# Reordering the start-up of the first layer: ACT-computed statistics for the first two row tiles, an early Sqrt on ACT, and a new interleaving of the transpose, support, split and quantise steps on all engines

A Trainium2 kernel in raw Bass, reviewed for correctness before it was run.

## The reference

~~~python
import numpy as np
import jax
import jax.numpy as jnp
def _softmax(x, axis=-1):
    return jax.nn.softmax(x, axis=axis)
def _gelu(x):
    return jax.nn.gelu(x, approximate=True)
def _silu(x):
    return jax.nn.silu(x)
def _sigmoid(x):
    return jax.nn.sigmoid(x)
def _layernorm(x, axis=-1, eps=1e-05):
    m = jnp.mean(x, axis=axis, keepdims=True)
    v = jnp.var(x, axis=axis, keepdims=True)
    return (x - m) / jnp.sqrt(v + eps)
def _scatter_add(tgt, idx, src, axis=0):
    return tgt.at[idx].add(src)
def _segment_sum(src, seg, n):
    return jax.ops.segment_sum(src, seg, n)
kernel_name = 'mk_adj_preln_d2_adj_r2_83f32d'
def setup_inputs(seed: int=0):
    np.random.seed(seed)
    _w = jnp.asarray
    def _rec_inputs():
        import jax
        import jax.numpy as jnp
        _gk = jax.random.key(seed)
        x = 0.5 + 0.2887 * jax.random.normal(jax.random.fold_in(_gk, 1), (2048, 512), jnp.float32)
        _a = jax.random.bernoulli(jax.random.fold_in(_gk, 2), 0.000976562, (2048, 2048))
        _a = jnp.logical_or(_a, jnp.eye(2048, dtype=bool))
        _af = _a.astype(jnp.float32)
        _af = _af * jax.random.uniform(jax.random.fold_in(_gk, 3), (2048, 2048), jnp.float32, 0.05, 1)
        adj = _af
        return (x, adj)
    x, adj = _rec_inputs()
    def _L0_gnn_setup():
        import jax, jax.numpy as jnp
        import numpy as np
        NBITS = 4
        N_NODES = 4096
        IN_F = 512
        OUT_F = 512
        def _act_quant(x, alpha, b):
            n = float(2 ** b - 1)
            xd = x / alpha
            xc = jnp.minimum(xd, 1.0)
            xq = jnp.round(xc * n) / n
            return xq * alpha
        def _weight_quant(w, alpha, b):
            n = float(2 ** b - 1)
            wd = w / alpha
            wc = jnp.clip(wd, -1.0, 1.0)
            wq = jnp.round(jnp.abs(wc) * n) / n * jnp.sign(wc)
            return wq * alpha
        key = jax.random.key(seed)
        k1, k2, k3 = jax.random.split(key, 3)
        stdv = 1.0 / np.sqrt(OUT_F)
        inp = {'input': jax.random.uniform(k1, (N_NODES, IN_F), dtype=jnp.float32), 'adj': jax.random.uniform(k2, (N_NODES, N_NODES), dtype=jnp.float32), 'adj_scaling_factor': jnp.float32(2.0), 'weight': jax.random.uniform(k3, (IN_F, OUT_F), minval=-stdv, maxval=stdv, dtype=jnp.float32), 'wgt_alpha': jnp.float32(3.0), 'act_alpha': jnp.float32(1.0), 'act_alpha2': jnp.float32(1.0)}
        return inp
    _L0_gnn_all = _L0_gnn_setup()
    _L0_gnn_in = {k: v for k, v in _L0_gnn_all.items() if k in ('adj_scaling_factor', 'weight', 'wgt_alpha', 'act_alpha', 'act_alpha2')}
    del _L0_gnn_all
    def _L1_gnn_setup():
        import jax, jax.numpy as jnp
        import numpy as np
        N, H, E, HEADS = (1500, 512, 10000, 8)
        DK = H // HEADS
        key = jax.random.key(seed)
        k1, k2, k3, k4 = jax.random.split(key, 4)
        inst_feature = jax.random.normal(k1, (N, H), dtype=jnp.float32)
        rel_pair_index = jax.random.randint(k2, (E, 2), 0, N, dtype=jnp.int64)
        agg = jnp.zeros((N, N), dtype=jnp.float32)
        agg = agg.at[rel_pair_index[:, 0], rel_pair_index[:, 1]].set(1.0)
        agg = agg.at[jnp.arange(N), jnp.arange(N)].set(1.0)
        std = float(np.sqrt(2.0 / (H + DK)))
        Wq = jax.random.normal(k3, (H, H), dtype=jnp.float32) * std
        Wk = jax.random.normal(k4, (H, H), dtype=jnp.float32) * std
        bq = jnp.zeros((H,), dtype=jnp.float32)
        bk = jnp.zeros((H,), dtype=jnp.float32)
        return {'inst_feature': inst_feature, 'aggregator_matrix': agg, 'rel_pair_index': rel_pair_index, 'Wq': Wq, 'bq': bq, 'Wk': Wk, 'bk': bk}
    _L1_gnn_all = _L1_gnn_setup()
    _L1_gnn_in = {k: v for k, v in _L1_gnn_all.items() if k in ('rel_pair_index', 'Wq', 'bq', 'Wk', 'bk')}
    del _L1_gnn_all
    return {'x': x, 'adj': adj, 'L0_gnn_adj_scaling_factor': _L0_gnn_in['adj_scaling_factor'], 'L0_gnn_weight': _L0_gnn_in['weight'], 'L0_gnn_wgt_alpha': _L0_gnn_in['wgt_alpha'], 'L0_gnn_act_alpha': _L0_gnn_in['act_alpha'], 'L0_gnn_act_alpha2': _L0_gnn_in['act_alpha2'], 'L1_gnn_rel_pair_index': _L1_gnn_in['rel_pair_index'], 'L1_gnn_Wq': _L1_gnn_in['Wq'], 'L1_gnn_bq': _L1_gnn_in['bq'], 'L1_gnn_Wk': _L1_gnn_in['Wk'], 'L1_gnn_bk': _L1_gnn_in['bk']}
def reference(x, adj, L0_gnn_adj_scaling_factor, L0_gnn_weight, L0_gnn_wgt_alpha, L0_gnn_act_alpha, L0_gnn_act_alpha2, L1_gnn_rel_pair_index, L1_gnn_Wq, L1_gnn_bq, L1_gnn_Wk, L1_gnn_bk):
    import jax
    import jax.numpy as jnp
    def _L0_gnn_ref(input, adj, adj_scaling_factor, weight, wgt_alpha, act_alpha, act_alpha2):
        import jax, jax.numpy as jnp
        import numpy as np
        NBITS = 4
        N_NODES = 4096
        IN_F = 512
        OUT_F = 512
        def _act_quant(x, alpha, b):
            n = float(2 ** b - 1)
            xd = x / alpha
            xc = jnp.minimum(xd, 1.0)
            xq = jnp.round(xc * n) / n
            return xq * alpha
        def _weight_quant(w, alpha, b):
            n = float(2 ** b - 1)
            wd = w / alpha
            wc = jnp.clip(wd, -1.0, 1.0)
            wq = jnp.round(jnp.abs(wc) * n) / n * jnp.sign(wc)
            return wq * alpha
        bit = NBITS
        wb = bit - 1
        mean = jax.lax.stop_gradient(jnp.mean(weight))
        std = jax.lax.stop_gradient(jnp.std(weight, ddof=1))
        w_norm = (weight - mean) / std
        weight_q = _weight_quant(w_norm, wgt_alpha, wb)
        x = _act_quant(input, act_alpha, bit)
        wgt_delta = wgt_alpha / (2 ** (bit - 1) - 1)
        act_delta = act_alpha / (2 ** bit - 1)
        support = jnp.matmul(x / act_delta, weight_q / wgt_delta)
        support = support * act_delta * wgt_delta
        support = jax.nn.relu(support)
        support_q = _act_quant(support, act_alpha2, bit)
        support_delta = act_alpha2 / (2 ** bit - 1)
        output = jnp.matmul(adj / adj_scaling_factor, support_q / support_delta)
        return output * adj_scaling_factor * support_delta
    def _L1_gnn_ref(inst_feature, aggregator_matrix, rel_pair_index, Wq, bq, Wk, bk):
        import jax, jax.numpy as jnp
        import numpy as np
        N, H, E, HEADS = (1500, 512, 10000, 8)
        DK = H // HEADS
        n = inst_feature.shape[0]
        sub = rel_pair_index[:, 0]
        obj = rel_pair_index[:, 1]
        q = (inst_feature[sub] @ Wq.T + bq).reshape(-1, HEADS, DK)
        k = (inst_feature[obj] @ Wk.T + bk).reshape(-1, HEADS, DK)
        att = ((q * k).sum(-1) / np.sqrt(DK)).T.astype(inst_feature.dtype)
        scores = jnp.zeros((HEADS, n, n), dtype=inst_feature.dtype)
        scores = scores.at[:, sub, obj].set(att)
        mask = (1.0 - aggregator_matrix).astype(bool)
        scores = jnp.where(mask[None], -jnp.inf, scores)
        di = jnp.arange(n)
        scores = scores.at[:, di, di].set(1e-07)
        attn = jax.nn.softmax(scores, axis=2)
        aggregator_factor = attn.sum(axis=0) / HEADS
        return aggregator_factor @ inst_feature
    h = jnp.maximum(_layernorm(x, axis=-1), 0.0)
    x = x + _L0_gnn_ref(h, adj, L0_gnn_adj_scaling_factor, L0_gnn_weight, L0_gnn_wgt_alpha, L0_gnn_act_alpha, L0_gnn_act_alpha2)
    h = jnp.maximum(_layernorm(x, axis=-1), 0.0)
    x = x + _L1_gnn_ref(h, adj, L1_gnn_rel_pair_index, L1_gnn_Wq, L1_gnn_bq, L1_gnn_Wk, L1_gnn_bk)
    return x
_drawn_inputs = setup_inputs
def setup_inputs(seed=0):
    import zlib
    import numpy as np
    out = dict(_drawn_inputs(seed))
    spreads = {'L1_gnn_bq': (0.0, 0.1), 'L1_gnn_bk': (0.0, 0.1)}
    factors = {}
    for name, (base, spread) in spreads.items():
        noise = np.random.default_rng([zlib.crc32(name.encode()), seed]).standard_normal(out[name].shape)
        drawn = base * np.exp(spread * noise) if base else spread * noise
        out[name] = jnp.asarray(drawn.astype(out[name].dtype))
    for name, factor in factors.items():
        out[name] = (out[name] * factor).astype(out[name].dtype)
    return out
~~~

## The kernel before

This version passed the check below.

Parts that the change does not touch are left out, as marked.

~~~python
from contextlib import ExitStack
import concourse.bass as bass
from concourse import mybir
ALU = mybir.AluOpType
ACT = mybir.ActivationFunctionType
AX_X = mybir.AxisListType.X
F32 = mybir.dt.float32
F32R = mybir.dt.float32r
BF16 = mybir.dt.bfloat16
U8 = mybir.dt.uint8
I16 = mybir.dt.int16
I32 = mybir.dt.int32
P = 128
EPS = 1e-5
ACT_LEVELS = 15.0
WGT_LEVELS = 7.0
BELOW_ONE = 1.0 - 2.0**-24
S_SCALE, S_WA, S_AA, S_AA2 = range(4)
C_RSC, C_RWA, C_RAA, C_RAA2, C_QIN, C_SUP0, C_SUP, C_OUT0, C_OUT, C_W = range(10)
W_MEAN, W_D, W_SQ, W_VAR, W_INV, W_ROOT, W_SCALE, W_BIAS = range(8)
def gnn_kernel(nc, x, adj, adj_t, weight, scalars, pairs, wq_t, bq, wk_t, bk, is_pair, out):
    N, D = x.shape
    T = N // P
    KD = D // P
    GT = 4
    G = T // GT
    CHUNK = T * P
    PIECE = CHUNK // 4
    NE = pairs.shape[0]
    EP = next(p for p in range(P, 0, -1) if NE % p == 0)
    EC = NE // EP
    HEADS = 8
    DK = D // HEADS
    LAG = 2
    WARM_SUMS, WARM_FIRST, WARM_T, WARM_S = 14, 14, (12, 4), (0, 12)
    RAW = 7
    PARTS = 3
    RING = 4
    ctx = ExitStack()
    with ctx:
        def sb(name, shape, dt):
            return ctx.enter_context(nc.sbuf_tensor(name, shape, dt))
        def ps(name, shape, dt):
            return ctx.enter_context(nc.psum_tensor(name, shape, dt))
        def align(at):
            return (at + 31) // 32 * 32
        def over(name, shape, dt, at):
            return nc.alloc_sbuf_tensor_at(name, shape, dt, offset=at)
        def sem(name):
            return ctx.enter_context(nc.semaphore(name))
        x_sb = sb("x_sb", [P, T, D], F32)
        sup_at = align(nc.sbuf_base)
        sup = sb("sup", [P, T, D], F32R)
# ... lines 54 to 65 left out
        z_sup = sb("z_sup", [P, 2, D], I16)
        junk = sb("junk", [P, CHUNK], U8)
        ident = sb("ident", [P, P], BF16)
        ones = sb("ones", [P, P], F32)
        sc = sb("sc", [P, 4], F32)
        cn = sb("cn", [P, 10], F32)
        below = sb("below", [P, 1], F32)
        screen = sb("screen", [P, T], F32)
        ones_row = sb("ones_row", [P, 2], F32)
        flag = sb("flag", [P, 1], I32)
        w_st = sb("w_st", [P, KD, 6], F32)
        w_half = sb("w_half", [P, 2], F32)
        w_mv = sb("w_mv", [P, 2], F32)
        w_sm = sb("w_sm", [P, 8], F32)
        x0s = sb("x0s", [P, 2], F32)
        st = sb("st", [P, T + 1, 6], F32)
        mv = sb("mv", [P, T, 2], F32)
        ve = sb("ve", [P, T], F32)
        rv = sb("rv", [P, T], F32)
        rs = sb("rs", [P, T], F32)
        nt = sb("nt", [P, T], F32)
        nm = sb("nm", [P, T], F32)
        row = 4 * N
        kT = over("kT", [P, KD, N], F32, sup_at)
        qT = over("qT", [P, KD, N], F32, parts_at)
        wqT_sb = over("wqT_sb", [P, KD, D], F32, parts_at + 4 * row)
        wkT_sb = over("wkT_sb", [P, KD, D], F32, parts_at + 5 * row)
# ... lines 93 to 108 left out
        psT_i = [acc[4][:, :].bitcast(I16)[:, 0:D], acc[5][:, :].bitcast(I16)[:, 0:D]]
        first_ln = [(0, 1), (1, 1)] + [(t, 2) for t in range(2, T, 2)]
        second_ln = [(0, GT)] + [(t, 1) for t in range(GT, T)]
        FIRST = len(first_ln)
        x_loads = [(0, 1), (1, 1), (2, 2)] + [(g * GT, GT) for g in range(1, G)]
        x_in = [sem(f"x_in{n}") for n in range(len(x_loads))]
        w_in = [sem(f"w_in{k}") for k in range(KD)]
        sc_in = sem("sc_in")
        adj_in = [sem(f"adj_in{b}") for b in range(RAW)]
        const_ready = sem("const_ready")
        ident_zero = sem("ident_zero")
        dve_chain = sem("dve_chain")
        pool_chain = sem("pool_chain")
        w_sum = sem("w_sum")
        w_tot = sem("w_tot")
        w_var = sem("w_var")
        w_sd = sem("w_sd")
        w_scale = sem("w_scale")
        w_bias = sem("w_bias")
        w_rounded = sem("w_rounded")
        wq_ready = sem("wq_ready")
        consts_ready = sem("consts_ready")
        x0_summed = sem("x0_summed")
        x0_squared = sem("x0_squared")
        x0_var = sem("x0_var")
        var_ready = sem("var_ready")
        nm_ready = sem("nm_ready")
        inverse_ready = sem("inverse_ready")
        root_ready = sem("root_ready")
        r_ready = sem("r_ready")
        relu_ready = sem("relu_ready")
        hq_ready = sem("hq_ready")
        hqT_in_psum = sem("hqT_in_psum")
        hqT_ready = sem("hqT_ready")
        sup_in_psum = sem("sup_in_psum")
        z_ready = sem("z_ready")
        sup_ready = sem("sup_ready")
# ... lines 146 to 206 left out
        last_halves = [(acc[(T - 1) % 8], halves[0]), (acc[(T - 3) % 8], halves[1])]
        def first_no(t):
            return next(n + 1 for n, (a, m) in enumerate(first_ln) if a <= t < a + m)
        def second_no(t):
            return FIRST + next(n + 1 for n, (a, m) in enumerate(second_ln) if a <= t < a + m)
        block = ctx.enter_context(nc.Block())
        def general(eng):
            eng.wait_ge(flag_ready, 1)
            return eng.If(eng.value_load(flag[0:1, 0:1]) > 0)
        def one_ahead(eng, *sems):
            for s, step in sems:
                eng.sem_inc(s, step)
        @block.sync
        def _(sp):
            def load_x(n):
                a, m = x_loads[n]
                sp.dma_start(x_sb[:, a:a + m, :],
                             x[a * P:(a + m) * P, :].rearrange("(t p) d -> p t d", p=P)).then_inc(x_in[n], 16)
            def load_w(k):
                sp.dma_start(w_sb[:, k, :], weight[k * P:(k + 1) * P, :]).then_inc(w_in[k], 16)
            def load_adj(k):
                if k >= RAW:
                    wait_lo(sp, k - RAW)
                    sp.wait_ge(screened, k - RAW + 1)
                sp.dma_start(raw[:, k % RAW, :], adj_t[k]).then_inc(adj_in[k % RAW], 16)
            def store(t):
                for n, cols in enumerate([slice(0, D)] if t < T - 1 else halves):
                    if t < T - 1:
                        sp.wait_ge(out_ready, t + 1)
                    else:
                        sp.wait_ge(last_out_ready, n + 1)
                    sp.dma_start(out[t * P:(t + 1) * P, cols], ring[:, t % RING, cols]).then_inc(out_stored[t % RING], 16)
            load_x(0)
            for k in range(KD):
                load_w(k)
            load_x(1)
            load_x(2)
            load_adj(0)
            load_x(3)
            load_adj(1)
            load_x(4)
            load_adj(2)
            load_x(5)
            for k in range(3, RAW):
                load_adj(k)
            nxt = RAW
            for s in range(GT, T):
                upto = min(T, RAW + 2 * (s - GT + 1))
                while nxt < upto:
                    load_adj(nxt)
                    nxt += 1
                for t in (range(GT) if s == GT else [s - 1]):
                    store(t)
            sp.wait_ge(flag_ready, 1)
# ... lines 261 to 284 left out
        def _(act):
            def split_piece(p):
                k, q = p // 4, p % 4
                if q == 0:
                    act.wait_ge(adj_in[k % RAW], 16 * (k // RAW + 1))
                    wait_part_free(act, k)
                cols = slice(q * PIECE, (q + 1) * PIECE)
                nc.scalar.activation(hi[:, k % PARTS, cols], raw[:, k % RAW, cols], ACT.Copy).then_inc(hi_piece, 1)
            def split_hi(k):
                act.wait_ge(adj_in[k % RAW], 16 * (k // RAW + 1))
                wait_part_free(act, k)
                nc.scalar.activation(hi[:, k % PARTS, :], raw[:, k % RAW, :], ACT.Copy).then_inc(hi_ready, 1)
            def root(n, a, m):
                act.wait_ge(inverse_ready, n)
                nc.scalar.activation(rs[:, a:a + m], rv[:, a:a + m], ACT.Sqrt).then_inc(root_ready, 1)
            def screen_ones(k):
                act.wait_ge(adj_in[k % RAW], 16 * (k // RAW + 1))
                if k:
                    act.wait_ge(screened, k)
                nc.scalar.activation(junk[:, :], raw[:, k % RAW, :], ACT.Relu, bias=below[:, :],
                                     accum_out=screen[:, k:k + 1]).then_inc(screened, 1)
            def relu1(j):
                act.wait_ge(nm_ready, first_no(j))
                if j >= RING:
                    act.wait_ge(hq_ready, j - RING + 1)
                nc.scalar.activation(ring[:, j % RING, :], x_sb[:, j, :], ACT.Relu,
                                     bias=nm[:, j:j + 1]).then_inc(relu_ready, 1)
            def copy_T(j):
                act.wait_ge(hqT_in_psum, j + 1)
                if j >= 2:
                    act.wait_ge(sup_in_psum, j - 1)
                nc.scalar.activation(h_qT[:, j % 2, :], psT_i[j % 2], ACT.Copy).then_inc(hqT_ready, 1)
            def relu_sup(j):
                act.wait_ge(sup_in_psum, j + 1)
                if j >= 2:
                    act.wait_ge(sup_ready, j - 1)
                nc.scalar.activation(z_sup[:, j % 2, :], ps_S[j % 2][:, :], ACT.Relu,
                                     scale=cn[:, C_SUP:C_SUP + 1]).then_inc(z_ready, 1)
            def relu2(t):
                act.wait_ge(nm_ready, second_no(t))
                if t >= RING:
                    act.wait_ge(out_stored[t % RING], 16 * (t // RING))
                nc.scalar.activation(ring[:, t % RING, :], x_sb[:, t, :], ACT.Relu,
                                     bias=nm[:, t:t + 1]).then_inc(yp_ready, 1)
            def round_w(k):
                nc.scalar.activation(w_i[:, k, :], w_sb[:, k, :], ACT.Identity, bias=ws(W_BIAS),
                                     scale=ws(W_SCALE)).then_inc(w_rounded, 1)
            act.dma_start(sc[:, :], scalars.partition_broadcast(P)).then_inc(sc_in, 16)
            act.wait_ge(x_in[0], 16)
            nc.scalar.activation(junk[:, 0:D], x_sb[:, 0, :], ACT.Copy, accum_out=x0s[:, 0:1]).then_inc(x0_summed, 1)
            act.wait_ge(nm_ready, 1)
            nc.scalar.activation(junk[:, 0:D], x_sb[:, 0, :], ACT.Square, bias=nm[:, 0:1],
                                 accum_out=x0s[:, 1:2]).then_inc(x0_squared, 1)
            relu1(0)
            root(1, *first_ln[0])
            act.wait_ge(w_var, 1)
            W = D * D
            nc.scalar.activation(ws(W_ROOT), ws(W_INV), ACT.Sqrt, scale=-(W - 1.0) / W).then_inc(w_sd, 1)
            root(2, *first_ln[1])
            relu1(1)
            act.wait_ge(w_bias, 1)
            round_w(2)
            for j in range(T + LAG):
                if j < T:
                    copy_T(j)
                if j == 0:
                    round_w(3)
                if j % 2 == 0 and j + 2 < T:
                    n = first_no(j + 2)
                    root(n, *first_ln[n - 1])
                if j + 2 < T:
                    relu1(j + 2)
                if 1 <= j <= T:
                    relu_sup(j - 1)
                if j < T - 2:
                    split_piece(j)
                elif j <= T:
                    split_piece(2 * j - T + 2)
                    split_piece(2 * j - T + 3)
                if j == T + 1:
                    split_hi(GT + 1)
            act.wait_ge(const_ready, 3)
            seen = 0
            for s in range(GT, T):
                a, m = second_ln[s - GT]
                if s + 2 < T:
                    split_hi(s + 2)
                upto = min(s + 3, T, 2 * (s - GT + 1))
                if seen < upto:
                    screen_ones(seen)
                    seen += 1
                root(FIRST + 1 + s - GT, a, m)
                for t in range(a, a + m):
                    relu2(t)
# ... lines 379 to 381 left out
            assert seen == T
            root(FIRST + len(second_ln), T - 1, 1)
            with general(act):
                one_ahead(act, (g_qk_ready, 1))
                act.wait_ge(first_stored, 1)
                act.wait_ge(g_weights_in, 64)
                with act.Fori(0, T) as t:
                    act.wait_ge(g_projected, t + 2)
                    for o in range(KD):
                        nc.scalar.activation(qT[:, o, bass.ds(t * P, P)], acc[1][:, o * P:(o + 1) * P], ACT.Identity,
                                             bias=bias_q[:, o:o + 1])
                        ins = nc.scalar.activation(kT[:, o, bass.ds(t * P, P)], acc[2][:, o * P:(o + 1) * P],
                                                   ACT.Identity, bias=bias_k[:, o:o + 1])
                    ins.then_inc(g_qk_ready, 1)
                with act.Fori(0, T) as t:
                    for h in range(HEADS):
                        act.wait_ge(g_max_ready, t * HEADS + (h + 1))
                        nc.scalar.activation(raw[:, 2, :], raw[:, 2, :], ACT.Exp, bias=soft[:, 1:2],
                                             accum_out=soft[:, 2:3]).then_inc(g_exp_ready, 1)
                    act.wait_ge(g_attnT_in_psum, t + 2)
                    act.wait_ge(g_out_in_psum, t + 1)
                    for b in range(KD):
                        ins = nc.scalar.activation(attn_T[:, b * D:(b + 1) * D], acc[b][:, :], ACT.Copy)
                    ins.then_inc(g_attnT_ready, 1)
        @block.gpsimd
        def _(pool):
            nc.gpsimd.memset(ident[:, :], 0.0).then_inc(ident_zero, 1)
            nc.gpsimd.memset(ones[:, :], 1.0).then_inc(const_ready, 1)
            pool.wait_ge(ident_zero, 1)
            nc.gpsimd.affine_select(out=ident[:, :], in_=ident[:, :], compare_op=ALU.not_equal, fill=1.0,
                                    base=0, pattern=[[-1, P]], channel_multiplier=1).then_inc(const_ready, 1)
            nc.gpsimd.memset(below[:, :], -BELOW_ONE).then_inc(const_ready, 1)
            done = [0]
            def chain(ins):
                done[0] += 1
                ins.then_inc(pool_chain, 1)
                pool.wait_ge(pool_chain, done[0])
            def negated_mean(n, a, m):
                pool.wait_ge(var_ready, n - 1)
                nc.gpsimd.tensor_scalar(nm[:, a:a + m], mv[:, a:a + m, 0], -1.0, None, ALU.mult).then_inc(nm_ready, 1)
            def refine(n, a, m, layer):
                r, v, q = rs[:, a:a + m], ve[:, a:a + m], nt[:, a:a + m]
                pool.wait_ge(root_ready, n)
                chain(nc.gpsimd.tensor_tensor(q, r, r, ALU.mult))
                chain(nc.gpsimd.tensor_tensor(q, q, v, ALU.mult))
                chain(nc.gpsimd.tensor_scalar(q, q, -0.5, 1.5, ALU.mult, ALU.add))
                ins = nc.gpsimd.tensor_tensor(r, r, q, ALU.mult)
                if layer == 0:
                    chain(ins)
                    pool.wait_ge(consts_ready, 1)
                    ins = nc.gpsimd.tensor_scalar(r, r, cn[:, C_QIN:C_QIN + 1], None, ALU.mult)
                ins.then_inc(r_ready, 1)
            pool.wait_ge(x0_summed, 1)
            nc.gpsimd.tensor_scalar(nm[:, 0:1], x0s[:, 0:1], -1.0 / D, None, ALU.mult).then_inc(nm_ready, 1)
            pool.wait_ge(x0_squared, 1)
            nc.gpsimd.tensor_scalar(ve[:, 0:1], x0s[:, 1:2], 1.0 / D, EPS, ALU.mult, ALU.add).then_inc(x0_var, 1)
            refine(1, *first_ln[0], 0)
            for n in range(2, FIRST + 1):
                negated_mean(n, *first_ln[n - 1])
                refine(n, *first_ln[n - 1], 0)
            for s in range(GT, T):
                n = FIRST + 1 + s - GT
                negated_mean(n, *second_ln[s - GT])
                refine(n, *second_ln[s - GT], 1)
            with general(pool):
                pool.wait_ge(first_stored, 1)
                nc.gpsimd.memset(raw[:, 0, :], 0.0).then_inc(g_zeroed, 1)
                nc.gpsimd.iota(iota[:, :], pattern=[[1, N]], base=0, channel_multiplier=0,
                               allow_small_or_imprecise_dtypes=True).then_inc(g_iota, 1)
                nc.gpsimd.memset(ident32[:, :], 0.0).then_inc(g_iota, 1)
                nc.gpsimd.iota(row_id[:, :], pattern=[[0, 1]], base=-P, channel_multiplier=1,
                               allow_small_or_imprecise_dtypes=True).then_inc(g_iota, 1)
                pool.wait_ge(g_iota, 3)
                nc.gpsimd.affine_select(out=ident32[:, :], in_=ident32[:, :], compare_op=ALU.not_equal, fill=1.0,
                                        base=0, pattern=[[-1, P]], channel_multiplier=1).then_inc(g_iota, 1)
                pool.wait_ge(g_pairs_zero, 16 * T)
                pool.wait_ge(g_pair_at, 1)
                table = is_pair.rearrange("n (m a) -> (n m) a", a=1)
                for c in range(EC):
                    if c:
                        pool.wait_ge(g_scattered, 16 * c)
                    nc.gpsimd.indirect_dma_start(
                        table, bass.IndirectOffsetOnAxis(ap=pair_at[0:EP, c:c + 1], axis=0), ones[0:EP, 0:1], None,
                    ).then_inc(g_scattered, 16)
        STEPS = 8 + 4 * HEADS - 1
        MASKED = 3e38
        DIAGONAL = 1e-7
        def general_vector(dve):
# ... lines 470 to 474 left out
            for t in range(T):
                dve.wait_ge(g_h2_scaled, t + 1)
                nc.vector.tensor_scalar(h2[:, t, :], h2[:, t, :], 0.0, None, ALU.max).then_inc(g_h2, 1)
            dve.wait_ge(g_h2, T)
            dve.wait_ge(g_pairs_in, 16)
            nc.vector.scalar_tensor_tensor(pair_at[0:EP, :], pair_sb[0:EP, :, 0], float(N), pair_sb[0:EP, :, 1],
                                           ALU.mult, ALU.add).then_inc(g_pair_at, 1)
            dve.wait_ge(g_scattered, 16 * EC)
            with dve.Fori(0, T) as t:
# ... lines 484 to 489 left out
            with dve.Fori(0, T) as t:
# ... lines 491 to 508 left out
                for h in range(HEADS):
# ... lines 510 to 516 left out
                    chain(nc.vector.reduce_max(soft[:, 0:1], raw[:, 2, :], AX_X))
                    nc.vector.tensor_scalar(soft[:, 1:2], soft[:, 0:1], -1.0, None, ALU.mult).then_inc(g_max_ready, 1)
                    dve.wait_ge(g_exp_ready, t * HEADS + (h + 1))
                    chain(nc.vector.reciprocal(soft[:, 3:4], soft[:, 2:3]))
# ... lines 521 to 529 left out
                nc.vector.scalar_tensor_tensor(out_stage, acc[4][:, :], 1.0 / HEADS, x_sb[:, t, :],
                                               ALU.mult, ALU.add).then_inc(g_out_ready, 1)
                assert done[0] == STEPS
        @block.vector
        def _(dve):
            done = [0]
            def step(ins):
                done[0] += 1
                ins.then_inc(dve_chain, 1)
                return done[0]
            def chain(ins):
                dve.wait_ge(dve_chain, step(ins))
            def cc(i):
                return cn[:, i:i + 1]
            def scs(i):
                return sc[:, i:i + 1]
            def constants():
                dve.wait_ge(sc_in, 16)
                chain(nc.vector.reciprocal(cn[:, C_RSC:C_RAA2 + 1], sc[:, :]))
                nc.vector.tensor_scalar(cc(C_QIN), cc(C_RAA), ACT_LEVELS, None, ALU.mult)
                nc.vector.tensor_scalar(cc(C_W), cc(C_RWA), WGT_LEVELS, None, ALU.mult)
                nc.vector.scalar_tensor_tensor(cc(C_SUP0), scs(S_AA), 1.0 / WGT_LEVELS, scs(S_WA), ALU.mult, ALU.mult)
                chain(nc.vector.tensor_tensor(cc(C_OUT0), cc(C_RSC), scs(S_SCALE), ALU.mult))
                nc.vector.tensor_tensor(cc(C_SUP), cc(C_SUP0), cc(C_RAA2), ALU.mult)
                nc.vector.scalar_tensor_tensor(cc(C_OUT), cc(C_OUT0), 1.0 / ACT_LEVELS, scs(S_AA2), ALU.mult,
                                               ALU.mult).then_inc(consts_ready, 1)
            def wait_x(t):
                for n, (a, m) in enumerate(x_loads):
                    if a == t:
                        dve.wait_ge(x_in[n], 16)
            def stats(t):
                return nc.vector.bn_stats(st[:, t, :], x_sb[:, t, :])
            def mean_var(after, a, m):
                dve.wait_ge(dve_chain, after)
                for t in range(a, a + m):
                    ins = nc.vector.bn_aggr(mv[:, t, :], st[:, t, :])
                return step(ins)
            def variance(after, a, m):
                dve.wait_ge(dve_chain, after)
                nc.vector.tensor_scalar(ve[:, a:a + m], mv[:, a:a + m, 1], EPS, None, ALU.add).then_inc(var_ready, 1)
            def inverse(n, a, m):
                dve.wait_ge(var_ready, n - 1)
                nc.vector.reciprocal(rv[:, a:a + m], ve[:, a:a + m]).then_inc(inverse_ready, 1)
            def quantise_h(j):
                dve.wait_ge(relu_ready, j + 1)
                dve.wait_ge(r_ready, first_no(j))
                if j >= 2:
                    dve.wait_ge(hqT_in_psum, j - 1)
                nc.vector.tensor_scalar(h_i[:, j % 2, :], ring[:, j % RING, :], rs[:, j:j + 1], ACT_LEVELS, ALU.mult,
                                        ALU.min).then_inc(hq_ready, 1)
            def quantise_sup(i):
                dve.wait_ge(z_ready, i + 1)
                nc.vector.tensor_scalar(sup[:, i, :], z_sup[:, i % 2, :], ACT_LEVELS, None, ALU.min).then_inc(sup_ready, 1)
            def lo_of_piece(p):
                k, q = p // 4, p % 4
                dve.wait_ge(hi_piece, p + 1)
# ... lines 586 to 592 left out
            def result(t):
                dve.wait_ge(yp_ready, t + 1)
                dve.wait_ge(r_ready, second_no(t))
                nc.vector.scalar_tensor_tensor(ring[:, t % RING, :], ring[:, t % RING, :], rs[:, t:t + 1], x_sb[:, t, :],
                                               ALU.mult, ALU.add).then_inc(out_ready, 1)
            def last_result(t):
                n = FIRST + len(second_ln)
                r, v, q = (z[:, t:t + 1] for z in (rs, ve, nt))
                dve.wait_ge(out_stored[t % RING], 16 * (t // RING))
                relu_at = step(nc.vector.tensor_scalar(ring[:, t % RING, :], x_sb[:, t, :], mv[:, t, 0:1], 0.0,
                                                       ALU.subtract, ALU.max))
                dve.wait_ge(root_ready, n)
                chain(nc.vector.tensor_tensor(q, r, r, ALU.mult))
                chain(nc.vector.scalar_tensor_tensor(q, q, -0.5, v, ALU.mult, ALU.mult))
                chain(nc.vector.scalar_tensor_tensor(r, q, 1.5, r, ALU.add, ALU.mult))
                dve.wait_ge(dve_chain, relu_at)
                for cols in halves:
                    nc.vector.scalar_tensor_tensor(ring[:, t % RING, cols], ring[:, t % RING, cols], r, x_sb[:, t, cols],
                                                   ALU.mult, ALU.add).then_inc(last_out_ready, 1)
            def w_stats(k):
                dve.wait_ge(w_in[k], 16)
                return nc.vector.bn_stats(w_st[:, k, :], w_sb[:, k, :])
            def round_w(k):
                nc.vector.tensor_scalar(w_i[:, k, :], w_sb[:, k, :], ws(W_MEAN), ws(W_SCALE), ALU.subtract,
                                        ALU.mult).then_inc(dve_chain, 1)
                done[0] += 1
                return done[0]
            def clip_w(k):
                nc.vector.tensor_scalar(w_q[:, k, :], w_i[:, k, :], WGT_LEVELS, -WGT_LEVELS, ALU.min,
                                        ALU.max).then_inc(wq_ready, 1)
            constants()
            w_stats(0)
            chain(w_stats(1))
            nc.vector.bn_aggr(w_half[:, :], w_st[:, 0:KD // 2, :].rearrange("p k s -> p (k s)")).then_inc(w_sum, 1)
            w_stats(2)
            dve.wait_ge(x0_var, 1)
            nc.vector.reciprocal(rv[:, 0:1], ve[:, 0:1]).then_inc(inverse_ready, 1)
            after = step(w_stats(3))
            dve.wait_ge(w_tot, 1)
            nc.vector.tensor_scalar(ws(W_MEAN), ps_S[0][:, 0:1], 1.0 / P, None, ALU.mult)
            dve.wait_ge(dve_chain, after)
            chain(nc.vector.bn_aggr(w_mv[:, :], w_st[:, :, :].rearrange("p k s -> p (k s)")))
            chain(nc.vector.tensor_tensor(w_mv[:, 0:1], w_mv[:, 0:1], ws(W_MEAN), ALU.subtract))
            nc.vector.scalar_tensor_tensor(w_mv[:, 1:2], w_mv[:, 0:1], w_mv[:, 0:1], w_mv[:, 1:2], ALU.mult,
                                           ALU.add).then_inc(w_sum, 1)
            wait_x(1)
            stats_at = step(stats(1))
            dve.wait_ge(w_tot, 2)
            chain(nc.vector.tensor_scalar(w_sm[:, W_D:W_SQ + 1], ps_S[1][:, 0:2], 1.0 / P, None, ALU.mult))
            chain(nc.vector.scalar_tensor_tensor(ws(W_VAR), ws(W_D), ws(W_D), ws(W_SQ), ALU.mult, ALU.subtract))
            nc.vector.reciprocal(ws(W_INV), ws(W_VAR)).then_inc(w_var, 1)
            W = D * D
            nc.vector.tensor_tensor(ws(W_MEAN), ws(W_MEAN), ws(W_D), ALU.add)
            nc.vector.tensor_scalar(ws(W_VAR), ws(W_VAR), -W / (W - 1.0), None, ALU.mult)
            variance(mean_var(stats_at, *first_ln[1]), *first_ln[1])
            quantise_h(0)
            dve.wait_ge(w_sd, 1)
            chain(nc.vector.tensor_tensor(ws(W_D), ws(W_ROOT), ws(W_ROOT), ALU.mult))
            nc.vector.tensor_tensor(ws(W_SQ), ws(W_ROOT), cc(C_W), ALU.mult)
            chain(nc.vector.scalar_tensor_tensor(ws(W_D), ws(W_D), -0.5, ws(W_VAR), ALU.mult, ALU.mult))
            nc.vector.scalar_tensor_tensor(ws(W_SCALE), ws(W_D), 1.5, ws(W_SQ), ALU.add, ALU.mult).then_inc(w_scale, 1)
            inverse(2, *first_ln[1])
            dve.wait_ge(w_scale, 1)
            nc.vector.scalar_tensor_tensor(ws(W_BIAS), ws(W_SCALE), -1.0, ws(W_MEAN), ALU.mult, ALU.mult).then_inc(w_bias, 1)
            rounded = [round_w(k) for k in range(KD // 2)]
            for k in range(KD // 2):
                dve.wait_ge(dve_chain, rounded[k])
                clip_w(k)
            wait_x(2)
            stats(2)
            after = step(stats(3))
            for k in range(KD // 2, KD):
                dve.wait_ge(w_rounded, k - KD // 2 + 1)
                clip_w(k)
            variance(mean_var(after, *first_ln[2]), *first_ln[2])
            inverse(3, *first_ln[2])
            nxt = 4
            for j in range(T + 2):
                if j + 1 < T:
                    quantise_h(j + 1)
                if 1 <= j <= T:
                    lo_of_piece(j - 1)
                if nxt < T:
                    wait_x(nxt)
                    ins = stats(nxt)
                    if nxt % 2:
                        n = first_no(nxt)
                        variance(mean_var(step(ins), *first_ln[n - 1]), *first_ln[n - 1])
                        inverse(n, *first_ln[n - 1])
                    nxt += 1
                if 1 <= j <= T:
                    quantise_sup(j - 1)
                if j == T:
                    lo_of_piece(T)
                    lo_of_piece(T + 1)
                if j == T + 1:
                    lo_of_piece(T + 2)
                    lo_of_piece(T + 3)
                    split_lo(GT + 1)
            for s in range(GT, T + 1):
                a, m = second_ln[s - GT]
                sources = ([(t, acc[t % 8], slice(0, D)) for t in range(a, a + m)] if s < T else
                           [(a, bank, cols) for bank, cols in last_halves])
                for n, (t, bank, cols) in enumerate(sources):
                    dve.wait_ge(acc_done, a + n + 1)
                    nc.vector.scalar_tensor_tensor(x_sb[:, t, cols], bank[:, cols], cc(C_OUT), x_sb[:, t, cols],
                                                   ALU.mult, ALU.add).then_inc(x1_ready, 1)
                    if s == T:
                        dve.wait_ge(x1_ready, a + n + 1)
                        ins = nc.vector.bn_stats(st[:, a + n, :], x_sb[:, t, cols])
                if s < T:
                    for t in range(a, a + m):
                        dve.wait_ge(x1_ready, t + 1)
                        ins = stats(t)
                    after = mean_var(step(ins), a, m)
                else:
                    dve.wait_ge(dve_chain, step(ins))
                    after = step(nc.vector.bn_aggr(mv[:, a, :], st[:, a:a + 2, :].rearrange("p h s -> p (h s)")))
                variance(after, a, m)
# ... lines 712 to 719 left out
                if s + 2 == T:
                    dve.wait_ge(screened, T)
                    chain(nc.vector.reduce_sum(ones_row[:, 0:1], screen[:, 0:T], AX_X))
                    nc.vector.tensor_scalar(ones_row[:, 1:2], ones_row[:, 0:1], 0.0, None, ALU.is_gt).then_inc(row_counted, 1)
                if s + 1 == T:
                    dve.wait_ge(flag_sum, 1)
# ... lines 726 to 729 left out
        def _(pe):
            def transposes(j):
# ... lines 732 to 737 left out
                ins.then_inc(hqT_in_psum, 1)
            def support(j):
                pe.wait_ge(hqT_ready, j + 1)
                if j == 0:
# ... lines 742 to 750 left out
            def part(ring_of, slot, at):
                return ring_of[:, slot, at * P:(at + 1) * P]
            def aggregate_first(j):
                k = j // GT
                pe.wait_ge(sup_ready, j + 1)
# ... lines 756 to 765 left out
            def aggregate(t):
# ... lines 767 to 769 left out
                if t >= 8:
                    pe.wait_ge(x1_ready, t - 8 + 1)
                for bank, cols in [(acc[t % 8], slice(0, D))] if t < T - 1 else last_halves:
                    if t == T - 1 and cols is halves[1]:
                        pe.wait_ge(x1_ready, T - 2)
# ... lines 775 to 778 left out
                                               start=False, stop=(j == T - 1))
                    ins.then_inc(acc_done, 1)
            pe.wait_ge(const_ready, 2)
            def warm_up(count):
                for _ in range(count):
                    nc.tensor.matmul(acc[0][:, 0:P], ident[:, :], ident[:, :], start=True, stop=True)
            pe.wait_ge(w_sum, 1)
            nc.tensor.matmul(ps_S[0][:, 0:1], ones[:, :], w_half[:, 0:1], start=True, stop=True).then_inc(w_tot, 1)
            warm_up(WARM_SUMS)
            pe.wait_ge(w_sum, 2)
            nc.tensor.matmul(ps_S[1][:, 0:2], ones[:, :], w_mv[:, :], start=True, stop=True).then_inc(w_tot, 1)
            warm_up(WARM_FIRST)
            for j in range(T + LAG):
                if j < T:
                    transposes(j)
                if j < LAG:
                    warm_up(WARM_T[j])
                if 1 <= j <= T:
                    support(j - 1)
                if j < LAG:
                    warm_up(WARM_S[j])
                if j >= LAG:
                    aggregate_first(j - LAG)
            for t in range(GT, T):
                if t == T - 1:
                    pe.wait_ge(row_counted, 1)
                    pe.wait_ge(x1_ready, 9)
                    nc.tensor.matmul(acc[0][:, 0:1], ones[:, :], ones_row[:, 1:2], start=True, stop=True).then_inc(flag_sum, 1)
                aggregate(t)
            with general(pe):
                one_ahead(pe, (g_projected, 1), (g_scores, 1), (g_attnT_in_psum, 1), (g_out_in_psum, 1))
                pe.wait_ge(first_stored, 1)
                pe.wait_ge(g_iota, 4)
                pe.wait_ge(g_weights_in, 64)
                pe.wait_ge(g_h2, T)
# ... lines 814 to 849 left out
def kernel(x, adj, L0_gnn_adj_scaling_factor, L0_gnn_weight, L0_gnn_wgt_alpha, L0_gnn_act_alpha, L0_gnn_act_alpha2,
# ... lines 851 to 855 left out
    N, D = x.shape
    T, GT = N // P, 4
# ... lines 858 to 874 left out
    args = [nc.dram_tensor(n, a.shape, mybir.dt.from_np(a.dtype), kind="ExternalInput").ap() for n, a in arrays.items()]
    out = nc.dram_tensor("out", x.shape, F32, kind="ExternalOutput").ap()
    is_pair = nc.dram_tensor("is_pair", (N, N), F32, kind="Internal").ap()
# ... lines 878 to 881 left out
~~~

## The change

The change shortens the kernel's start. Row tile 0 is loaded from the ACT queue while SP begins with the weights. A dummy square root runs on ACT while the first loads are in flight. The layer-norm sums of tiles 0 and 1 are taken on ACT with accumulator outputs, which relieves DVE of tile 1, and `constants()` moves behind the weight statistics. The first trips of the ACT, DVE and PE loops are written out by hand so that each support matmul follows its transpose sooner, and the steady loops resume at `j = 4` (`j = 3` on DVE).

~~~diff
--- before.py
+++ after.py
@@ -30,10 +30,10 @@
     EP = next(p for p in range(P, 0, -1) if NE % p == 0)
     EC = NE // EP
     HEADS = 8
     DK = D // HEADS
-    LAG = 2
-    WARM_SUMS, WARM_FIRST, WARM_T, WARM_S = 14, 14, (12, 4), (0, 12)
+    EARLY = 2
+    WARM_SUMS, WARM_FIRST, WARM_T = 16, 12, (24, 12)
     RAW = 7
     PARTS = 3
     RING = 4
     ctx = ExitStack()
@@ -76,9 +76,10 @@
         w_st = sb("w_st", [P, KD, 6], F32)
         w_half = sb("w_half", [P, 2], F32)
         w_mv = sb("w_mv", [P, 2], F32)
         w_sm = sb("w_sm", [P, 8], F32)
-        x0s = sb("x0s", [P, 2], F32)
+        xs = sb("xs", [P, EARLY, 2], F32)
+        root_of_one = sb("root_of_one", [P, 1], F32)
         st = sb("st", [P, T + 1, 6], F32)
         mv = sb("mv", [P, T, 2], F32)
         ve = sb("ve", [P, T], F32)
         rv = sb("rv", [P, T], F32)
@@ -127,11 +128,12 @@
         w_bias = sem("w_bias")
         w_rounded = sem("w_rounded")
         wq_ready = sem("wq_ready")
         consts_ready = sem("consts_ready")
-        x0_summed = sem("x0_summed")
-        x0_squared = sem("x0_squared")
-        x0_var = sem("x0_var")
+        table_ready = sem("table_ready")
+        x_summed = sem("x_summed")
+        x_squared = sem("x_squared")
+        x_var = sem("x_var")
         var_ready = sem("var_ready")
         nm_ready = sem("nm_ready")
         inverse_ready = sem("inverse_ready")
         root_ready = sem("root_ready")
@@ -235,9 +237,8 @@
                         sp.wait_ge(out_ready, t + 1)
                     else:
                         sp.wait_ge(last_out_ready, n + 1)
                     sp.dma_start(out[t * P:(t + 1) * P, cols], ring[:, t % RING, cols]).then_inc(out_stored[t % RING], 16)
-            load_x(0)
             for k in range(KD):
                 load_w(k)
             load_x(1)
             load_x(2)
@@ -328,35 +329,59 @@
                                      bias=nm[:, t:t + 1]).then_inc(yp_ready, 1)
             def round_w(k):
                 nc.scalar.activation(w_i[:, k, :], w_sb[:, k, :], ACT.Identity, bias=ws(W_BIAS),
                                      scale=ws(W_SCALE)).then_inc(w_rounded, 1)
+            def sums(t):
+                act.wait_ge(x_in[t], 16)
+                if t:
+                    act.wait_ge(x_squared, t)
+                nc.scalar.activation(junk[:, 0:D], x_sb[:, t, :], ACT.Copy, accum_out=xs[:, t, 0:1]).then_inc(x_summed, 1)
+                act.wait_ge(nm_ready, t + 1)
+                nc.scalar.activation(junk[:, 0:D], x_sb[:, t, :], ACT.Square, bias=nm[:, t:t + 1],
+                                     accum_out=xs[:, t, 1:2]).then_inc(x_squared, 1)
+            act.dma_start(x_sb[:, 0, :], x[0:P, :]).then_inc(x_in[0], 16)
             act.dma_start(sc[:, :], scalars.partition_broadcast(P)).then_inc(sc_in, 16)
-            act.wait_ge(x_in[0], 16)
-            nc.scalar.activation(junk[:, 0:D], x_sb[:, 0, :], ACT.Copy, accum_out=x0s[:, 0:1]).then_inc(x0_summed, 1)
-            act.wait_ge(nm_ready, 1)
-            nc.scalar.activation(junk[:, 0:D], x_sb[:, 0, :], ACT.Square, bias=nm[:, 0:1],
-                                 accum_out=x0s[:, 1:2]).then_inc(x0_squared, 1)
+            act.wait_ge(const_ready, 1)
+            nc.scalar.activation(root_of_one[:, :], ones[:, 0:1], ACT.Sqrt).then_inc(table_ready, 1)
+            sums(0)
             relu1(0)
             root(1, *first_ln[0])
+            sums(1)
             act.wait_ge(w_var, 1)
             W = D * D
             nc.scalar.activation(ws(W_ROOT), ws(W_INV), ACT.Sqrt, scale=-(W - 1.0) / W).then_inc(w_sd, 1)
+            relu1(1)
             root(2, *first_ln[1])
-            relu1(1)
+            copy_T(0)
             act.wait_ge(w_bias, 1)
             round_w(2)
-            for j in range(T + LAG):
+            round_w(3)
+            split_piece(0)
+            relu_sup(0)
+            copy_T(1)
+            root(3, *first_ln[2])
+            relu1(2)
+            split_piece(1)
+            relu_sup(1)
+            relu1(3)
+            copy_T(2)
+            copy_T(3)
+            root(4, *first_ln[3])
+            split_piece(2)
+            relu1(4)
+            relu1(5)
+            relu_sup(2)
+            split_piece(3)
+            for j in range(4, T + 2):
+                if j <= T:
+                    relu_sup(j - 1)
                 if j < T:
                     copy_T(j)
-                if j == 0:
-                    round_w(3)
                 if j % 2 == 0 and j + 2 < T:
                     n = first_no(j + 2)
                     root(n, *first_ln[n - 1])
                 if j + 2 < T:
                     relu1(j + 2)
-                if 1 <= j <= T:
-                    relu_sup(j - 1)
                 if j < T - 2:
                     split_piece(j)
                 elif j <= T:
                     split_piece(2 * j - T + 2)
@@ -416,34 +441,43 @@
                 done[0] += 1
                 ins.then_inc(pool_chain, 1)
                 pool.wait_ge(pool_chain, done[0])
             def negated_mean(n, a, m):
-                pool.wait_ge(var_ready, n - 1)
+                pool.wait_ge(var_ready, n - EARLY)
                 nc.gpsimd.tensor_scalar(nm[:, a:a + m], mv[:, a:a + m, 0], -1.0, None, ALU.mult).then_inc(nm_ready, 1)
-            def refine(n, a, m, layer):
+            def refine(n, a, m):
                 r, v, q = rs[:, a:a + m], ve[:, a:a + m], nt[:, a:a + m]
                 pool.wait_ge(root_ready, n)
                 chain(nc.gpsimd.tensor_tensor(q, r, r, ALU.mult))
                 chain(nc.gpsimd.tensor_tensor(q, q, v, ALU.mult))
                 chain(nc.gpsimd.tensor_scalar(q, q, -0.5, 1.5, ALU.mult, ALU.add))
-                ins = nc.gpsimd.tensor_tensor(r, r, q, ALU.mult)
-                if layer == 0:
-                    chain(ins)
-                    pool.wait_ge(consts_ready, 1)
-                    ins = nc.gpsimd.tensor_scalar(r, r, cn[:, C_QIN:C_QIN + 1], None, ALU.mult)
-                ins.then_inc(r_ready, 1)
-            pool.wait_ge(x0_summed, 1)
-            nc.gpsimd.tensor_scalar(nm[:, 0:1], x0s[:, 0:1], -1.0 / D, None, ALU.mult).then_inc(nm_ready, 1)
-            pool.wait_ge(x0_squared, 1)
-            nc.gpsimd.tensor_scalar(ve[:, 0:1], x0s[:, 1:2], 1.0 / D, EPS, ALU.mult, ALU.add).then_inc(x0_var, 1)
-            refine(1, *first_ln[0], 0)
-            for n in range(2, FIRST + 1):
+                return nc.gpsimd.tensor_tensor(r, r, q, ALU.mult)
+            def scale_r(a, m):
+                r = rs[:, a:a + m]
+                pool.wait_ge(consts_ready, 1)
+                nc.gpsimd.tensor_scalar(r, r, cn[:, C_QIN:C_QIN + 1], None, ALU.mult).then_inc(r_ready, 1)
+            def mean_of_sum(t):
+                pool.wait_ge(x_summed, t + 1)
+                nc.gpsimd.tensor_scalar(nm[:, t:t + 1], xs[:, t, 0:1], -1.0 / D, None, ALU.mult).then_inc(nm_ready, 1)
+            def var_of_squares(t):
+                pool.wait_ge(x_squared, t + 1)
+                nc.gpsimd.tensor_scalar(ve[:, t:t + 1], xs[:, t, 1:2], 1.0 / D, EPS, ALU.mult, ALU.add).then_inc(x_var, 1)
+            mean_of_sum(0)
+            var_of_squares(0)
+            chain(refine(1, *first_ln[0]))
+            mean_of_sum(1)
+            scale_r(*first_ln[0])
+            var_of_squares(1)
+            chain(refine(2, *first_ln[1]))
+            scale_r(*first_ln[1])
+            for n in range(3, FIRST + 1):
                 negated_mean(n, *first_ln[n - 1])
-                refine(n, *first_ln[n - 1], 0)
+                chain(refine(n, *first_ln[n - 1]))
+                scale_r(*first_ln[n - 1])
             for s in range(GT, T):
                 n = FIRST + 1 + s - GT
                 negated_mean(n, *second_ln[s - GT])
-                refine(n, *second_ln[s - GT], 1)
+                refine(n, *second_ln[s - GT]).then_inc(r_ready, 1)
             with general(pool):
                 pool.wait_ge(first_stored, 1)
                 nc.gpsimd.memset(raw[:, 0, :], 0.0).then_inc(g_zeroed, 1)
                 nc.gpsimd.iota(iota[:, :], pattern=[[1, N]], base=0, channel_multiplier=0,
@@ -567,10 +601,16 @@
             def variance(after, a, m):
                 dve.wait_ge(dve_chain, after)
                 nc.vector.tensor_scalar(ve[:, a:a + m], mv[:, a:a + m, 1], EPS, None, ALU.add).then_inc(var_ready, 1)
             def inverse(n, a, m):
-                dve.wait_ge(var_ready, n - 1)
+                if n <= EARLY:
+                    dve.wait_ge(x_var, n)
+                else:
+                    dve.wait_ge(var_ready, n - EARLY)
                 nc.vector.reciprocal(rv[:, a:a + m], ve[:, a:a + m]).then_inc(inverse_ready, 1)
+            def normalise(n, last):
+                variance(mean_var(step(last), *first_ln[n - 1]), *first_ln[n - 1])
+                inverse(n, *first_ln[n - 1])
             def quantise_h(j):
                 dve.wait_ge(relu_ready, j + 1)
                 dve.wait_ge(r_ready, first_no(j))
                 if j >= 2:
@@ -619,33 +659,29 @@
                 return done[0]
             def clip_w(k):
                 nc.vector.tensor_scalar(w_q[:, k, :], w_i[:, k, :], WGT_LEVELS, -WGT_LEVELS, ALU.min,
                                         ALU.max).then_inc(wq_ready, 1)
-            constants()
             w_stats(0)
             chain(w_stats(1))
             nc.vector.bn_aggr(w_half[:, :], w_st[:, 0:KD // 2, :].rearrange("p k s -> p (k s)")).then_inc(w_sum, 1)
             w_stats(2)
-            dve.wait_ge(x0_var, 1)
-            nc.vector.reciprocal(rv[:, 0:1], ve[:, 0:1]).then_inc(inverse_ready, 1)
+            inverse(1, *first_ln[0])
             after = step(w_stats(3))
             dve.wait_ge(w_tot, 1)
             nc.vector.tensor_scalar(ws(W_MEAN), ps_S[0][:, 0:1], 1.0 / P, None, ALU.mult)
             dve.wait_ge(dve_chain, after)
             chain(nc.vector.bn_aggr(w_mv[:, :], w_st[:, :, :].rearrange("p k s -> p (k s)")))
             chain(nc.vector.tensor_tensor(w_mv[:, 0:1], w_mv[:, 0:1], ws(W_MEAN), ALU.subtract))
             nc.vector.scalar_tensor_tensor(w_mv[:, 1:2], w_mv[:, 0:1], w_mv[:, 0:1], w_mv[:, 1:2], ALU.mult,
                                            ALU.add).then_inc(w_sum, 1)
-            wait_x(1)
-            stats_at = step(stats(1))
+            constants()
             dve.wait_ge(w_tot, 2)
             chain(nc.vector.tensor_scalar(w_sm[:, W_D:W_SQ + 1], ps_S[1][:, 0:2], 1.0 / P, None, ALU.mult))
             chain(nc.vector.scalar_tensor_tensor(ws(W_VAR), ws(W_D), ws(W_D), ws(W_SQ), ALU.mult, ALU.subtract))
             nc.vector.reciprocal(ws(W_INV), ws(W_VAR)).then_inc(w_var, 1)
             W = D * D
             nc.vector.tensor_tensor(ws(W_MEAN), ws(W_MEAN), ws(W_D), ALU.add)
             nc.vector.tensor_scalar(ws(W_VAR), ws(W_VAR), -W / (W - 1.0), None, ALU.mult)
-            variance(mean_var(stats_at, *first_ln[1]), *first_ln[1])
             quantise_h(0)
             dve.wait_ge(w_sd, 1)
             chain(nc.vector.tensor_tensor(ws(W_D), ws(W_ROOT), ws(W_ROOT), ALU.mult))
             nc.vector.tensor_tensor(ws(W_SQ), ws(W_ROOT), cc(C_W), ALU.mult)
@@ -659,29 +695,36 @@
                 dve.wait_ge(dve_chain, rounded[k])
                 clip_w(k)
             wait_x(2)
             stats(2)
-            after = step(stats(3))
             for k in range(KD // 2, KD):
                 dve.wait_ge(w_rounded, k - KD // 2 + 1)
                 clip_w(k)
-            variance(mean_var(after, *first_ln[2]), *first_ln[2])
-            inverse(3, *first_ln[2])
-            nxt = 4
-            for j in range(T + 2):
+            quantise_h(1)
+            normalise(3, stats(3))
+            lo_of_piece(0)
+            quantise_sup(0)
+            wait_x(4)
+            stats(4)
+            lo_of_piece(1)
+            quantise_sup(1)
+            quantise_h(2)
+            normalise(4, stats(5))
+            quantise_h(3)
+            nxt = 6
+            for j in range(3, T + 2):
                 if j + 1 < T:
                     quantise_h(j + 1)
-                if 1 <= j <= T:
+                if j <= T:
                     lo_of_piece(j - 1)
-                if nxt < T:
-                    wait_x(nxt)
-                    ins = stats(nxt)
-                    if nxt % 2:
-                        n = first_no(nxt)
-                        variance(mean_var(step(ins), *first_ln[n - 1]), *first_ln[n - 1])
-                        inverse(n, *first_ln[n - 1])
-                    nxt += 1
-                if 1 <= j <= T:
+                for _ in range(2 if j == 3 else 1):
+                    if nxt < T:
+                        wait_x(nxt)
+                        ins = stats(nxt)
+                        if nxt % 2:
+                            normalise(first_no(nxt), ins)
+                        nxt += 1
+                if j <= T:
                     quantise_sup(j - 1)
                 if j == T:
                     lo_of_piece(T)
                     lo_of_piece(T + 1)
@@ -787,19 +830,23 @@
             warm_up(WARM_SUMS)
             pe.wait_ge(w_sum, 2)
             nc.tensor.matmul(ps_S[1][:, 0:2], ones[:, :], w_mv[:, :], start=True, stop=True).then_inc(w_tot, 1)
             warm_up(WARM_FIRST)
-            for j in range(T + LAG):
+            for j in range(EARLY):
+                transposes(j)
+                warm_up(WARM_T[j])
+                support(j)
+            aggregate_first(0)
+            transposes(2)
+            transposes(3)
+            aggregate_first(1)
+            support(2)
+            for j in range(4, T + 2):
+                if j <= T:
+                    support(j - 1)
                 if j < T:
                     transposes(j)
-                if j < LAG:
-                    warm_up(WARM_T[j])
-                if 1 <= j <= T:
-                    support(j - 1)
-                if j < LAG:
-                    warm_up(WARM_S[j])
-                if j >= LAG:
-                    aggregate_first(j - LAG)
+                aggregate_first(j - 2)
             for t in range(GT, T):
                 if t == T - 1:
                     pe.wait_ge(row_counted, 1)
                     pe.wait_ge(x1_ready, 9)
~~~

## The check

The check is the build for the chip, then a run in the instruction-level simulator with its race detector on. The run must end, and the outputs must be finite and agree with the reference within bounds. The ways it can end:

A. it passes
B. a data race: two accesses to the same memory (SBUF, PSUM or DRAM) that nothing orders, a PSUM bank conflict among them
C. a semaphore race: a wait that different increments can meet, or an increment or clear that is not ordered with a wait and can change what the wait sees
D. deadlock or hang: instructions wait on each other for ever, whether the build finds the cycle, the simulator stops, or the run times out
E. NaN or inf turns up in an output or on the way
F. wrong values: finite, but they differ from the reference by more than the check allows
G. a read of memory that was never written or still holds another tile's data, or an access out of bounds
H. the build refuses the kernel: no space, an operand or instruction that the hardware rules do not allow, or a check of the builder such as low-precision accumulation
I. the chip stops the program with an error

## The review, before the run

Deadlock is the first risk, because four hand-written prologues must agree.

**Start.**
- ACT `sums(0)` needs `nm_ready` 1, from Pool's `mean_of_sum(0)`. `root(1)` needs DVE's `inverse(1)`, which waits on `x_var` 1 from `var_of_squares(0)`.
- Pool then runs `chain(refine(1, ...))` on `root_ready` 1 and `mean_of_sum(1)` on `x_summed` 2. ACT has issued `root(1)` before `sums(1)`, so both arrive.
- `scale_r` needs `consts_ready`. DVE now issues `constants()` before `quantise_h(0)`, so `r_ready` 1 can arrive.
- `w_sd` follows `sums(1)` on ACT, whose inputs do not depend on `w_sd`. `inverse(2)` waits on `x_var` 2, posted after `x_squared` 2.

**Prologue.**
- `copy_T(0)`, `round_w(2)` and `round_w(3)` precede `relu_sup(0)`, so DVE can finish all four `clip_w` calls before `support(0)` is needed.
- `quantise_h(1)`, `transposes(1)`, `copy_T(1)`, `support(1)` and `relu_sup(1)` form a chain with no backward edge.
- `transposes(3)` needs `hq_ready` 4, hence `relu1(3)`. ACT issues that before `copy_T(2)`.
- `support(2)` follows `aggregate_first(1)`, whose `sup_ready` 2 comes from `quantise_sup(1)`.

**Steady loop.** ACT and PE trip `j` need DVE trip `j-1`. DVE trip `j` needs `relu_sup(j-1)` from ACT trip `j`. DVE takes tiles 6 and 7 at `j == 3` and tile `j+4` afterwards, so the inverse for `first_no(j+2)` is ready when ACT asks for it.

**Coverage.**
- ACT: `relu1` 0–5 then 6–15; `copy_T` 0–3 then 4–15; `relu_sup` 0–2 then 3–15; `root` 1–4 then 5–9; pieces 0–3, 4–13, then 14–19.
- DVE: `quantise_h` 0–3 then 4–15; `quantise_sup` and `lo_of_piece` 0–1 then 2–15, with pieces 16–19 in the unchanged tail.
- PE: transposes 0–3 then 4–15; support 0–2 then 3–15; `aggregate_first` 0–1 then 2–15.
- Each step occurs once and in rising order, so the counted waits keep their meaning.

**Renumbered semaphore.** The first layer now posts `var_ready` 7 times (n = 3..9). The second layer starts at n = 10 and waits on n − 2 = 8; the last is 22 − 2 = 20 = 7 + 13. `r_ready` and `nm_ready` still count 9 before layer two. The one remaining `x_in[0]` post is from ACT.

**Buffers and banks.**
- `transposes(3)` overwrites acc[5] after `support(1)` waited for `copy_T(1)`.
- `support(i)` always follows `aggregate_first(i-2)`, which implies `relu_sup(i-2)` is done. Both orders hold even if the omitted bodies carry no explicit wait.
- `h_qT`, `z_sup`, `h_i` and `ring` keep their own guards.
- Warm-up matmuls into acc[0] all precede `aggregate_first(0)`.
- `junk`: `sums(1)` waits on `x_squared`. The later full-width `screen_ones(0)` is ordered through `x_var` 2, `inverse_ready` 2 and `root(2)`.
- DVE no longer waits on `x_in[1]`, but reaches it through ACT, Pool and `r_ready` 2 before updating that tile in place.

**DVE read-after-write.** The removed variance call used to separate the `W_VAR` rescale from its reader. The `chain(...)` on the `W_ROOT` square now covers it, since DVE finishes in order. `C_W` is covered by the chain inside `constants()`.

**Pool.** `chain(refine(...))` waits before `scale_r` rewrites `r`. The new wait `const_ready` 1 relies on in-order Pool increments, as the old wait on 2 did.

**Build and numerics.** The new storage is a few bytes, `root_of_one` has no reader, and one semaphore is added. `xs[:, t, 0:1]` is `[P, 1]`, as the accumulator needs. Tile 1 uses the formula tile 0 already passed with. The accumulator sums fp32 results (the Trainium skill, ScalarE activation tables), so the U8 `junk` does not affect it. A rounding flip near a quantisation step is possible but rare.

The least trusted place is the hand-written prologue against the omitted bodies of `transposes`, `support` and `aggregate_first`.

A 0.88, B 0.04, C 0.01, D 0.03, E 0.003, F 0.02, G 0.005, H 0.01, I 0.002.

Forecast: A.

## The result

The version failed with a data race.

~~~text
RaceCondition: Single-core race (core 0)
WRITE(w_sm) without proper synchronization with prior op READ(w_sm) which is DVE instruction #21, but this WRITE is only synchronized with DVE instructions through #20.
Prior Instruction I-1282 : DVE TensorTensor out=[dt.float32@w_sm_set:[[8, 128], [1, 1]]] in=[dt.float32@w_sm_set:[[8, 128], [1, 1]], dt.float32@w_sm_set+1:[[8, 128], [1, 1]]] op=AluOpType.add 
Current Instruction I-1288 : DVE TensorTensor wait:S[w_sd]>=1 out=[dt.float32@w_sm_set+1:[[8, 128], [1, 1]]] in=[dt.float32@w_sm_set+5:[[8, 128], [1, 1]], dt.float32@w_sm_set+5:[[8, 128], [1, 1]]] op=AluOpType.mult  update:S[dve_chain]++1
~~~

## The repair

A later version passed the same check. Against the failing version:

~~~diff
--- before.py
+++ after.py
@@ -673,21 +673,22 @@
             chain(nc.vector.tensor_tensor(w_mv[:, 0:1], w_mv[:, 0:1], ws(W_MEAN), ALU.subtract))
             nc.vector.scalar_tensor_tensor(w_mv[:, 1:2], w_mv[:, 0:1], w_mv[:, 0:1], w_mv[:, 1:2], ALU.mult,
                                            ALU.add).then_inc(w_sum, 1)
             constants()
             dve.wait_ge(w_tot, 2)
             chain(nc.vector.tensor_scalar(w_sm[:, W_D:W_SQ + 1], ps_S[1][:, 0:2], 1.0 / P, None, ALU.mult))
             chain(nc.vector.scalar_tensor_tensor(ws(W_VAR), ws(W_D), ws(W_D), ws(W_SQ), ALU.mult, ALU.subtract))
             nc.vector.reciprocal(ws(W_INV), ws(W_VAR)).then_inc(w_var, 1)
             W = D * D
-            nc.vector.tensor_tensor(ws(W_MEAN), ws(W_MEAN), ws(W_D), ALU.add)
-            nc.vector.tensor_scalar(ws(W_VAR), ws(W_VAR), -W / (W - 1.0), None, ALU.mult)
+            step(nc.vector.tensor_tensor(ws(W_MEAN), ws(W_MEAN), ws(W_D), ALU.add))
+            after = step(nc.vector.tensor_scalar(ws(W_VAR), ws(W_VAR), -W / (W - 1.0), None, ALU.mult))
             quantise_h(0)
+            dve.wait_ge(dve_chain, after)
             dve.wait_ge(w_sd, 1)
             chain(nc.vector.tensor_tensor(ws(W_D), ws(W_ROOT), ws(W_ROOT), ALU.mult))
             nc.vector.tensor_tensor(ws(W_SQ), ws(W_ROOT), cc(C_W), ALU.mult)
             chain(nc.vector.scalar_tensor_tensor(ws(W_D), ws(W_D), -0.5, ws(W_VAR), ALU.mult, ALU.mult))
             nc.vector.scalar_tensor_tensor(ws(W_SCALE), ws(W_D), 1.5, ws(W_SQ), ALU.add, ALU.mult).then_inc(w_scale, 1)
             inverse(2, *first_ln[1])
             dve.wait_ge(w_scale, 1)
             nc.vector.scalar_tensor_tensor(ws(W_BIAS), ws(W_SCALE), -1.0, ws(W_MEAN), ALU.mult, ALU.mult).then_inc(w_bias, 1)
             rounded = [round_w(k) for k in range(KD // 2)]
~~~

## Why

The fault is a write-after-read on the DVE, on column `W_D` of `w_sm`.

The reader is `nc.vector.tensor_tensor(ws(W_MEAN), ws(W_MEAN), ws(W_D), ALU.add)`. In the message this is I-1282, whose second input is `w_sm_set+1`, and `W_D` is index 1. The writer is `chain(nc.vector.tensor_tensor(ws(W_D), ws(W_ROOT), ws(W_ROOT), ALU.mult))`, I-1288, whose output is `w_sm_set+1` and whose inputs are `w_sm_set+5`, the `W_ROOT` column.

The tool's numbers can be counted out in the changed DVE code, starting at 1:
- `w_stats(0)` and `w_stats(1)` are 1 and 2, the `w_half` aggregate is 3, `w_stats(2)` is 4, `inverse(1)` is 5 and `w_stats(3)` is 6.
- The `W_MEAN` scaling is 7, the `w_mv` aggregate is 8, and the two `w_mv` operations are 9 and 10.
- `constants()` issues seven instructions, 11 to 17.
- The `W_D:W_SQ + 1` scaling is 18, the `W_VAR` operation is 19 and the reciprocal into `W_INV` is 20.
- The `W_MEAN` add is 21, the `W_VAR` rescale is 22, `quantise_h(0)` is 23 and the `W_D` square is 24.

Instruction 20 carries `.then_inc(w_var, 1)`. ACT waits with `act.wait_ge(w_var, 1)` and then posts `w_sd`. So `dve.wait_ge(w_sd, 1)` proves DVE work only through #20.

The waits inside `quantise_h(0)` prove less. `relu_ready` 1 says nothing of these instructions. `r_ready` 1 comes from Pool's `scale_r`, which reaches back to `consts_ready` (#17) and `inverse_ready` 1 (#5). Neither #21 nor #22 posts any semaphore. When the write at #24 is checked, the read at #21 is one past what any wait covers, which is what the message states.

In the version before, `variance(mean_var(stats_at, *first_ln[1]), *first_ln[1])` stood between the rescale and `quantise_h(0)`. `mean_var` stepped a `bn_aggr` issued after both `w_sm` instructions, and `variance` waited for that step on `dve_chain`. The checker counts coverage as "through" an instruction number, so that wait also covered the add. Moving tile 1's statistics to ACT removed the call and its incidental ordering.

The repair gives both operations a `step(...)` and places `dve.wait_ge(dve_chain, after)` before the `w_sd` wait. `after` is the cumulative count including the rescale, so the wait passes only once the add and the rescale have both finished. This is a real ordering of reader before writer and cures the race in the checker's model. All of the repair belongs to it. Because coverage runs through an instruction number, the step on the rescale alone would probably suffice; that is not run. Putting the wait after `quantise_h(0)` instead of before it leaves the fix intact, since `quantise_h` does not touch `w_sm`.

One point is not settled. The reciprocal #20 reads `W_VAR` and the rescale #22 overwrites it with no wait between them. That pair stood in the passing version, was not reported here, and still stands in the repaired one. Nothing shown says why the checker accepts it.

## On a chip

Nothing shown suggests harm on a chip: the writer comes after the reader on one engine, with the `W_VAR` rescale and `quantise_h(0)` issued between them, and it waits for an ACT result as well. Between two DVE instructions, the Trainium skill (VectorE: DVE Perf Modes) measures stale data for a read after a write with no semaphore, and says one intervening DVE operation removed it. A write after a read by an earlier instruction is not measured there, so this is an inference from the code and that page.

## The review in hindsight

The review reached the right place and stopped one hazard short. It wrote: "The removed variance call used to separate the `W_VAR` rescale from its reader. The `chain(...)` on the `W_ROOT` square now covers it, since DVE finishes in order."

That closes the read-after-write on `W_VAR`, but it was the only dependence on `w_sm` examined across the removed call. The chained square is itself a writer of `W_D`, and the `W_MEAN` add just above the rescale reads `W_D`. `chain` waits after its own instruction, so it cannot order that instruction behind an earlier one.

The printed code showed this. The two `w_sm` instructions after the `w_var` reciprocal post no semaphore, and the waits left before the square are `relu_ready`, `r_ready` and `w_sd`. Following `w_sd` back through `act.wait_ge(w_var, 1)` ends at the reciprocal, one instruction before the reader. B was given 0.04.

## What to carry to other kernels

When a call with a semaphore wait is removed or moved, list every instruction that the wait used to cover, and find the later accesses to each location those instructions read or wrote. Check write-after-read as well as read-after-write, and on the same engine too, because this race detector reported one here. A wait answered by another engine proves this engine's work only up to the last instruction whose signal that engine had waited for, directly or through others, and a wait placed after an instruction does nothing to order that instruction behind earlier ones.
